# A change to a kernel

A Trainium2 kernel in raw Bass. Each change is traced through the code before it is run; then its result is given, and at the end why.

## The inputs

From the reference program:

~~~python
kernel_name = 'mk_gnn_preln_d1_gnn_r8_ac0864'
_drawn_inputs = setup_inputs
def setup_inputs(seed: int=0):
    np.random.seed(seed)
    _w = jnp.asarray
    def _rec_inputs():
        import jax
        import jax.numpy as jnp
        _gk = jax.random.key(seed)
        x = -0.0005121 + 1.001 * jax.random.normal(jax.random.fold_in(_gk, 1), (12500, 64), jnp.float32)
        src = jax.random.randint(jax.random.fold_in(_gk, 2), (200000,), 0, 12500, jnp.int32)
        dst = jnp.minimum((12500 * jax.random.uniform(jax.random.fold_in(_gk, 3), (200000,)) ** 2.0).astype(jnp.int32), 99999)
        _o = jnp.argsort(dst, stable=True)
        src = src[_o]
        dst = dst[_o]
        return (x, src, dst)
    x, src, dst = _rec_inputs()
    def _L0_gnn_setup():
        import jax, jax.numpy as jnp
        import numpy as np
        N_NODES = 6250
        N_EDGES = 100000
        D_FEAT = 64
        D_HID = 128
        key = jax.random.key(seed)
        k_hid, k_w1, k_w2, k_src, k_dst = jax.random.split(key, 5)
        hid = jax.random.normal(k_hid, (N_NODES, D_FEAT), dtype=jnp.float32)
        W1 = jax.random.normal(k_w1, (2 * D_FEAT, D_HID), dtype=jnp.float32) * (1.0 / np.sqrt(2 * D_FEAT))
        b1 = jnp.zeros((D_HID,), dtype=jnp.float32)
        W2 = jax.random.normal(k_w2, (D_HID, D_FEAT), dtype=jnp.float32) * (1.0 / np.sqrt(D_HID))
        b2 = jnp.zeros((D_FEAT,), dtype=jnp.float32)
        src_idx = jax.random.randint(k_src, (N_EDGES,), 0, N_NODES, dtype=jnp.int64 if jax.config.jax_enable_x64 else jnp.int32)
        dst_idx = jax.random.randint(k_dst, (N_EDGES,), 0, N_NODES, dtype=jnp.int64 if jax.config.jax_enable_x64 else jnp.int32)
        return {'hid': hid, 'W1': W1, 'b1': b1, 'W2': W2, 'b2': b2, 'src_idx': src_idx, 'dst_idx': dst_idx}
    _L0_gnn_all = _L0_gnn_setup()
    _L0_gnn_in = {k: v for k, v in _L0_gnn_all.items() if k in ('W1', 'b1', 'W2', 'b2')}
    del _L0_gnn_all
    return {'x': x, 'src': src, 'dst': dst, 'L0_gnn_W1': _L0_gnn_in['W1'], 'L0_gnn_b1': _L0_gnn_in['b1'], 'L0_gnn_W2': _L0_gnn_in['W2'], 'L0_gnn_b2': _L0_gnn_in['b2']}
def setup_inputs(seed=0):
    import zlib
    import numpy as np
    out = dict(_drawn_inputs(seed))
    spreads = {'L0_gnn_b1': (0.0, 0.1), 'L0_gnn_b2': (0.0, 0.1)}
    factors = {}
    for name, (base, spread) in spreads.items():
        noise = np.random.default_rng([zlib.crc32(name.encode()), seed]).standard_normal(out[name].shape)
        drawn = base * np.exp(spread * noise) if base else spread * noise
        out[name] = jnp.asarray(drawn.astype(out[name].dtype))
    for name, factor in factors.items():
        out[name] = (out[name] * factor).astype(out[name].dtype)
    return out
~~~

## The kernel

This version passes the check below. Parts that the changes do not touch are left out, as marked.

~~~python
import math
from contextlib import ExitStack
import concourse.bass as bass
from concourse import mybir
F32 = mybir.dt.float32
BF16 = mybir.dt.bfloat16
I32 = mybir.dt.int32
ALU = mybir.AluOpType
U16 = mybir.dt.uint16
ACT = mybir.ActivationFunctionType
AX = mybir.AxisListType
NODES, FEAT, HID, EDGES = 12500, 64, 128, 200000
# ... lines 13 to 23 left out
QUADS = -(-EDGES // QE)
# ... lines 25 to 28 left out
RAW, RAW_A = 10, 6
SLOTS, RING = 36, 26
AHEAD_LEAST, AHEAD_STEP = 8, 48
WINDOWS = 8
COUNTS = 16
Q0 = 26
COUPLES = -(-(QUADS - Q0) // 2)
GROUP_SIZES = ((126, 4), (320, 2), (QT * 128, 1))
def groups():
    first, sizes = Q0, []
    for to, size in GROUP_SIZES:
# ... lines 40 to 44 left out
GROUP = [None] * Q0 + [i for i, quads in enumerate(GROUPS) for _ in quads]
def couple(m):
    return range(Q0 + 2 * m, min(Q0 + 2 * m + 2, QUADS))
def couple_of(n):
    return (n - Q0) // 2
# ... lines 50 to 55 left out
BLOCK = [k for m in range(COUPLES) for k, groups_k in enumerate(BLOCKS) if GROUP[Q0 + 2 * m] in groups_k]
BLOCK_END = [couple_of(GROUPS[groups_k[-1]][-1]) for groups_k in BLOCKS]
PARTS = [sorted({GROUP[n] for n in couple(m)}) for m in range(COUPLES)]
def parts_to(m):
    return sum(len(p) for p in PARTS[:m])
# ... lines 61 to 82 left out
DENSE = max(near(n)[-1] for n in range(Q0)) + 1
NC = 4 * Q0
# ... lines 85 to 87 left out
TALLIES = [(i, 4 * n + c) for i in range(DGROUPS) for n in range(Q0) for c in range(4)
# ... lines 89 to 101 left out
PRODUCT_ROUND = tally_round(len(TALLIES) - 1) + 7
# ... lines 103 to 105 left out
SPREAD_FROM = PRODUCT_ROUND
MEMBER_FROM = PRODUCT_ROUND
# ... lines 108 to 119 left out
assert DENSE <= BT * NP and MEAN_AT_OF[0] < COUPLES
# ... lines 121 to 125 left out
def gnn_kernel(nc, x, src, dst, W1, b1, W2, b2, out):
    p_table = nc.dram_tensor("p_table", [NODES, HID], F32).ap()
    q_table = nc.dram_tensor("q_table", [NODES + WIN, HID], F32).ap()
# ... lines 129 to 131 left out
    with ctx:
# ... lines 133 to 138 left out
        ident = sb("ident", [128, 128])
# ... lines 140 to 143 left out
        w1 = sb("w1", [128, 2, 2, HID])
        b1_all = sb("b1_all", [NP, HID])
        w2 = sb("w2", [HID, FEAT])
# ... lines 147 to 151 left out
        r_two, r_diff, r_var, r_rstd, r_shift = (
            sb(n, [128, 4 * RAW]) for n in ("r_two", "r_diff", "r_var", "r_rstd", "r_shift"))
# ... lines 154 to 159 left out
        sums_u = sb("sums_u", [HID, 2, 2 * WIN])
        raw_stats = sums_u[:, :, :].rearrange("p k w -> p (k w)")[:, 0:24 * RAW].rearrange("p (j s) -> p j s", s=6)
# ... lines 162 to 179 left out
        idx_raw = sb("idx_raw", [128, 4 * RAW], I32)
# ... lines 181 to 184 left out
        g = sb("g", [128, SLOTS, 4 * HID])
        slots = g[:, :, :].rearrange("p k c -> p (k c)")
        P_AT, UNIT_COLS = RAW * 512, 2 * UNIT * HID
        HT_AT = SLOTS * 512 - PAIRS * NP
        RAW_AT = HT_AT - 4 * RAW * FEAT
# ... lines 190 to 192 left out
        raw_h = slots[:, RAW_AT:RAW_AT + 4 * RAW * FEAT].rearrange("p (j f) -> p j f", f=FEAT)
# ... lines 194 to 203 left out
        p_rows = above_ring(3072, 1024, F32).rearrange("p (j h) -> p j h", h=HID)
# ... lines 205 to 216 left out
        qw = [(work if k < 4 else w1_flat)[:, HID * (k % 4):HID * (k % 4 + 1)] for k in range(WINDOWS)]
# ... lines 218 to 242 left out
        raw_scaled, raw_h_done, raw_psum, raw_turned, raw_p_psum, raw_p_done = sems(
            "raw_scaled raw_h_done raw_psum raw_turned raw_p_psum raw_p_done")
# ... lines 245 to 251 left out
        gathered = [sem(f"gathered{k}") for k in range(RING // 2)]
        rel_out = sem("rel_out")
        rows_there = [sem(f"rows_there{k}") for k in range(2)]
        window_in = [sem(f"window_in{k}") for k in range(WINDOWS)]
        spread_done, zq_done, z_done, r_done, u_psum, u_copied, v_psum, v_done = sems(
            "spread_done zq_done z_done r_done u_psum u_copied v_psum v_done")
# ... lines 258 to 265 left out
        windows_shifted, windows_counted, rows_in, rows_used, m_made, m_turned, counted, item_done, all_added = sems(
            "windows_shifted windows_counted rows_in rows_used m_made m_turned counted item_done all_added")
        w_loaded, m_spread, q_spread, z_made, r_made, u_made, u_moved, v_made = \
            window_in[0], spread_done, zq_done, z_done, r_done, u_psum, u_copied, v_psum
# ... lines 270 to 284 left out
        def chunks_of(n):
            return CHUNKS - 4 * n if n == QUADS - 1 else 4
# ... lines 287 to 294 left out
        def slot(n):
            return (n - Q0) % RING
        def fars_to(m):
            return max(m - SPREAD_FROM, 0) + max(m - MEMBER_FROM, 0)
        def chunks_in(m):
            return sum(chunks_of(n) for n in couple(m))
        def rows_of_p(m):
            k = slot(Q0 + 2 * m)
            return g[:, k:k + 2, :].rearrange("p k c -> p (k c)")[:, 0:HID * chunks_in(m)]
        def rows_landed(m):
            rounds, k = divmod(m, RING // 2)
            return 128 * (rounds - (2 * k < RAW)) + 16 * chunks_in(m)
# ... lines 307 to 321 left out
        def first_rows_in(eng):
            eng.wait_ge(raw_p_done, RAW)
            for k in range(RAW // 2, RING // 2):
                eng.wait_ge(gathered[k], 128)
        def items(eng, per_quad, per_window, after=None):
# ... lines 327 to 340 left out
        def _(sp):
# ... lines 342 to 350 left out
            sp.dma_start(idx_raw[:, :].rearrange("p (n c) -> p n c", c=4),
                         src[Q0 * QE:(Q0 + RAW) * QE].rearrange("(n p c) -> p n c", p=128, c=4)).then_inc(idx_in, 16)
# ... lines 353 to 359 left out
            def store_units(table, stage, staged, stored):
                for u in range(UNITS):
                    b = slice(UNIT * u, UNIT * u + unit_pairs(u))
                    rows = stage[u % STAGES].rearrange("p (b h) -> p b h", h=2 * HID)[:, 0:unit_pairs(u), :]
# ... lines 364 to 384 left out
            def load_window(i, first):
                k = i % WINDOWS
                if i >= WINDOWS:
                    sp.wait_ge(zq_done, couple_of(GROUPS[i - WINDOWS][-1]) + 1)
                sp.dma_start(qw[k], q_table[bass.ds(first, WIN), :]).then_inc(window_in[k], 16)
            def load_rows(j):
                if j >= 2:
                    sp.wait_ge(spread_done, parts_to(2 * (j - 1)))
                sp.dma_start(rows_of[j % 2], rel_table[Q0 + 4 * j:Q0 + 4 * j + 4, :]
# ... lines 394 to 419 left out
            def dense(m):
                if m == TALLY_ROUND - 3:
                    sp.dma_start(q_dense, q_table[0:DENSE, :]).then_inc(q_dense_in, 16)
                for i in range(DGROUPS):
                    if m == tally_round(TALLY_LAST[i]) + 6:
                        store_tallies(i)
                if m == PRODUCT_ROUND:
                    load_p_rows(0)
                for k, d in products_in(m - 2):
                    load_tallies(DENSE * k + d, k, d)
                for k in range(1, SPANS):
                    if m == SPAN_FIRST[k - 1] + 4:
                        load_p_rows(k)
            def fast():
                stores = 0
                sp.wait_ge(rel_out, 16)
                for m in range(COUPLES):
                    if m % 2 == 0:
                        load_rows(m // 2)
                    for n in couple(m):
                        if (n - Q0) % 8 == 0:
                            firsts = first_nodes(sp, n)
                        if n == GROUPS[GROUP[n]][0]:
                            load_window(GROUP[n], firsts[(n - Q0) % 8])
                    dense(m)
# ... lines 445 to 450 left out
            def general():
                def load_general(n, j, m):
# ... lines 453 to 455 left out
                    sp.dma_start(qw[0], q_table[bass.ds(at, WIN), :]).then_inc(w_loaded, 16)
# ... lines 457 to 462 left out
        def _(pool):
            nc.gpsimd.memset(ident[:, :], 0.0).then_inc(idents, 1)
            pool.wait_ge(idents, 1)
            nc.gpsimd.affine_select(out=ident[:, :], in_=ident[:, :], compare_op=ALU.not_equal, fill=1.0,
# ... lines 467 to 474 left out
            for n in range(RAW):
# ... lines 476 to 481 left out
            def gather(n):
                r = n - Q0
                if r == RAW or n % 128 == 0:
                    pool.wait_ge(src_table, n // 128 + 1)
                if r == RAW_SLOT:
                    pool.wait_ge(raw_psum, RAW // 2)
# ... lines 488 to 492 left out
                for j in range(chunks_of(n)):
                    nc.gpsimd.indirect_dma_start(
                        out=g[:, slot(n), j * HID:(j + 1) * HID], out_offset=None, in_=p_table,
                        in_offset=bass.IndirectOffsetOnAxis(ap=src_e[:, 4 * n + j:4 * n + j + 1], axis=0))\
                        .then_inc(gathered[slot(n) // 2], 16)
            def fast():
                for n in range(Q0 + RING, QUADS):
                    gather(n)
            def general():
                first_rows_in(pool)
                pool.wait_ge(src_table, QT)
                for n in range(QUADS):
                    pool.wait_ge(rows_used, n + 1)
                    for j in range(4):
                        nc.gpsimd.indirect_dma_start(
                            out=g[:, 0, j * HID:(j + 1) * HID], out_offset=None, in_=p_table,
                            in_offset=bass.IndirectOffsetOnAxis(ap=src_e[:, 4 * n + j:4 * n + j + 1], axis=0))\
                            .then_inc(rows_in, 16)
            for n in range(Q0 + RAW, Q0 + RING):
# ... lines 512 to 514 left out
        def _(act):
# ... lines 516 to 520 left out
            act.dma_start(b1_all[:, :], b1.rearrange("(o h) -> o h", o=1).to_broadcast([NP, HID])).then_inc(b1_in, 16)
# ... lines 522 to 536 left out
            def ht_of(u):
                b = slice(UNIT * u, UNIT * u + unit_pairs(u))
                act.wait_ge(ht_psum, u + 1)
                nc.scalar.activation(ht[:, b, :], h_bank[u % 2][:, 0:NP * unit_pairs(u)]
                                     .rearrange("p (b n) -> p b n", n=NP), ACT.Relu).then_inc(ht_done, 1)
# ... lines 542 to 554 left out
                    load_root(LOADS.index(u + 1))
                ht_of(u)
                if u:
                    p_of(u - 1)
                if u == 9:
                    src_of(0, bank[6])
            p_of(UNITS - 1)
            def raw_t_of(r):
                act.wait_ge(raw_psum, r + 1)
                if r >= 2:
                    act.wait_ge(raw_p_psum, 2 * (r - 1))
                nc.scalar.activation(raw_t[:, r % 2, :, :], h_bank[r % 2][:, :].rearrange("p (k e) -> p k e", k=4),
                                     ACT.Relu).then_inc(raw_turned, 1)
            def raw_p_of(n):
                act.wait_ge(raw_p_psum, n + 1)
                nc.scalar.copy(g[:, n, :], bank[6 + n % 2][:, :]).then_inc(raw_p_done, 1)
            root_of(len(LOADS) - 1, 128, r_var[:, 0:4 * RAW_A])
            for r in range(RAW // 2):
                raw_t_of(r)
                if 2 * (r + 1) == RAW_A:
                    root_of(len(LOADS), 128, r_var[:, 4 * RAW_A:4 * RAW])
                raw_p_of(2 * r)
                raw_p_of(2 * r + 1)
            for t in range(1, QT):
                src_of(t, bank[6 + t % 2])
            no_sums(ZERO_ACT[1], ACOLS)
            act.wait_ge(dst_psum, QT)
            act.wait_ge(row_table, QT)
            no_sums(0, 2 * NE)
            def spread_of(m):
                act.wait_ge(rows_there[m // 2 % 2], 16 * (m // 4 + 1))
                at, w = 2 * QE * (m % 2), 128 * chunks_in(m)
                nc.scalar.activation(spreads[m % 2][:, 0:w], rows_of[m // 2 % 2][:, at:at + w], ACT.Abs,
                                     bias=rows_f[:, :], scale=-1.0).then_inc(far_done, 1)
                act.wait_ge(far_done, fars_to(m) + 1)
                at = 0
                for k, i in enumerate(PARTS[m]):
                    w = 128 * sum(chunks_of(n) for n in couple(m) if GROUP[n] == i)
                    j = (parts_to(m) + k) % COUNTS
                    to = spreads[m % 2][:, at:at + w]
                    nc.scalar.activation(to, to, ACT.Relu, bias=1.0, scale=-1.0, accum_out=count[:, j:j + 1])\
                        .then_inc(spread_done, 1)
                    at += w
            def members_of(m):
                act.wait_ge(u_psum, m - 1)
                for c in range(8):
                    last = nc.scalar.activation(member[:, m % 2, c, :], columns[:, :], ACT.Abs,
                                                bias=rel_e[:, NC + 8 * m + c:NC + 8 * m + c + 1], scale=-1.0)
                last.then_inc(far_done, 1)
                act.wait_ge(far_done, fars_to(m + 1))
                to = member[:, m % 2, :, :]
# ... lines 606 to 612 stand in the diff
                nc.scalar.copy(sums_u[:, k % 2, 0:w], u_bank[k % 2][:, 0:w]).then_inc(u_copied, 1)
            def far_low_of(p):
                if p >= TALLY_PLACES:
                    act.wait_ge(tallied, p - TALLY_PLACES + 1)
                j = TALLIES[p][1]
                nc.scalar.activation(low_hot[p % TALLY_PLACES], low_digits, ACT.Abs, bias=low_key[:, j:j + 1], scale=1.0)\
                    .then_inc(far_low_done, 1)
            def low_hot_of(p):
                act.wait_ge(far_low_done, p + 1)
                nc.scalar.activation(low_hot[p % TALLY_PLACES], low_hot[p % TALLY_PLACES], ACT.Relu, bias=1.0, scale=-1.0)\
                    .then_inc(low_hot_done, 1)
            def stage_tallies(i):
                act.wait_ge(tally_psum, i + 1)
                if i:
                    act.wait_ge(tally_out, 16 * i)
                nc.scalar.activation(tally_stage, tally_bank[i % 2][0:125, :], ACT.Copy,
                                     accum_out=edges_d[:, i:i + 1]).then_inc(tally_staged, 1)
            def dense(m):
                if m == TALLY_ROUND:
                    act.wait_ge(edge_keys, 10)
                    act.wait_ge(q_dense_psum, 1)
                for i in range(DGROUPS):
                    if m == tally_round(TALLY_LAST[i]) + 2:
                        stage_tallies(i)
                of = tallies(m)
                for p in of[0:1]:
                    far_low_of(p)
                for p in of:
                    if p + 1 in of:
                        far_low_of(p + 1)
                    low_hot_of(p)
            def fast():
                act.wait_ge(dst_table, QT)
                for m in range(COUPLES + 1):
                    if SPREAD_FROM <= m + 1 < COUPLES:
                        spread_of(m + 1)
                    if m < COUPLES:
# ... lines 650 to 652 left out
                    if MEMBER_FROM <= m + 1 < COUPLES:
                        members_of(m + 1)
                    dense(m)
            def general():
                first_rows_in(act)
                def window_general(n, j, m):
# ... lines 659 to 661 left out
                    nc.scalar.activation(g[:, 2, :], g[:, 1, :], ACT.Relu).then_inc(r_made, 1)
# ... lines 663 to 667 left out
        def _(dve):
# ... lines 669 to 674 left out
            nc.vector.tensor_copy(fold[:, :], ident[0:FEAT + 1, 0:FEAT + 1]).then_inc(fold_done, 1)
            nc.vector.memset(sums[:, ZERO_DVE[0]:ZERO_DVE[1]], 0.0).then_inc(v_zero, 1)
            def squares_of(n, st, a_two, a_diff, a_var):
                dve.wait_ge(stats_done, n + 1)
                nc.vector.tensor_tensor(a_two, st[:, :, 1], st[:, :, 4], ALU.add).then_inc(two_done, 1)
                nc.vector.tensor_tensor(a_diff, st[:, :, 1], st[:, :, 4], ALU.subtract).then_inc(diff_done, 1)
                nc.vector.tensor_tensor(a_var, st[:, :, 2], st[:, :, 5], ALU.add).then_inc(var_done, 1)
# ... lines 682 to 685 left out
                nc.vector.tensor_tensor(a_var, a_var, a_diff, ALU.add).then_inc(m2_done, 1)
# ... lines 687 to 704 left out
            def normalise(u):
# ... lines 706 to 709 left out
                for i in range(2 * unit_pairs(u)):
                    t = 2 * UNIT * u + i
                    last = nc.vector.tensor_scalar(hs[:, u % HS, i, :], xs[:, t, :], rstd[:, t:t + 1],
                                                   shift_n[:, t:t + 1], ALU.mult, ALU.add)
# ... lines 714 to 725 left out
            def raw_scales(n, at, to):
# ... lines 727 to 738 left out
                nc.vector.tensor_tensor(rows, rows, r_shift[:, s].unsqueeze(2).to_broadcast([128, 4 * (to - at), FEAT]),
                                        ALU.add).then_inc(raw_h_done, 1)
            def q_of(u):
# ... lines 742 to 744 left out
                for m in range(banks_of(u)):
                    nc.vector.tensor_tensor(q_stage[u % STAGES][:, 512 * m:512 * (m + 1)]
                                            .rearrange("p (t h) -> p t h", h=HID),
                                            rows_bank[(UNITS + u) % 2][m][0:NP, :].rearrange("p (t h) -> p t h", h=HID),
                                            b1_all[:, :].unsqueeze(1).to_broadcast([NP, 4, HID]),
                                            ALU.add).then_inc(q_staged, 1)
# ... lines 751 to 753 left out
            for u in range(UNITS):
                q_of(u)
                if u == 6:
                    raw_scales(len(LOADS), RAW_A, RAW)
# ... lines 758 to 767 left out
            for t in range(QT):
                nc.vector.tensor_scalar(limit[:, t:t + 1], rows_f[:, :], float(128 * t - LATE), 0.0,
                                        ALU.add, ALU.max).then_inc(limit_done, 1)
# ... lines 771 to 778 left out
            first = Q0
            nc.vector.memset(base[:, 0:Q0], 0.0).then_inc(base_done, 1)
# ... lines 781 to 789 left out
            for t in range(QT):
                nc.vector.scalar_tensor_tensor(diagonal[:, t, :], base[:, 128 * t:128 * (t + 1)], 1.0, ident[:, :],
# ... lines 792 to 796 left out
            nc.vector.scalar_tensor_tensor(worst[:, :], early[:, :], float(WIN), span[:, :],
                                           ALU.mult, ALU.add).then_inc(worst_done, 1)
            edge, below, above = limit[0:Q0, 0:1], early[0:Q0, 0:1], early[0:Q0, 1:2]
            dve.wait_ge(worst_done, 1)
            nc.vector.tensor_scalar(edge, rows_f[0:Q0, :], -BEFORE, 0.0, ALU.add, ALU.max).then_inc(dense_range, 1)
# ... lines 802 to 804 left out
            nc.vector.scalar_tensor_tensor(below, low[0:Q0, 0:1], 1.0, edge, ALU.add, ALU.is_lt).then_inc(dense_range, 1)
            dve.wait_ge(dense_range, 3)
            nc.vector.tensor_scalar(edge, rows_f[0:Q0, :], AFTER, 0.0, ALU.add, ALU.max).then_inc(dense_range, 1)
            dve.wait_ge(dense_range, 4)
            nc.vector.scalar_tensor_tensor(edge, edge, RISE, edge, ALU.mult, ALU.mult).then_inc(dense_range, 1)
            dve.wait_ge(dense_range, 5)
            nc.vector.tensor_tensor(above, edge, high[0:Q0, 0:1], ALU.is_lt).then_inc(dense_range, 1)
            dve.wait_ge(dense_range, 6)
            nc.vector.tensor_tensor(below, below, above, ALU.add).then_inc(dense_range, 1)
            dve.wait_ge(dense_range, 7)
            nc.vector.scalar_tensor_tensor(worst[0:Q0, 0:1], below, float(WIN), worst[0:Q0, 0:1],
                                           ALU.mult, ALU.add).then_inc(worst_done, 1)
            for t in range(QT):
                nc.vector.tensor_scalar(rel_q[:, t, :].rearrange("q (c e) -> q c e", c=4), edges_of(dst_f, t),
                                        low_group[:, t:t + 1], FAR, ALU.subtract, ALU.min).then_inc(row_table, 1)
            dve.wait_ge(span_psum, 2)
            nc.vector.tensor_copy(worst_i[:, :], bank[2][0:1, :]).then_inc(worst_done_i, 1)
            dve.wait_ge(worst_done_i, 1)
            nc.vector.tensor_reduce(widest[:, :], worst_i[:, 0:QUADS], AX.X, ALU.max).then_inc(widest_done, 1)
            nc.vector.tensor_copy(spans_i[:, :], bank[1][0:1, :]).then_inc(span_done_i, 1)
            nc.vector.tensor_copy(base_i[:, :], base[0:1, :]).then_inc(windows, 1)
            for t in range(QT):
                dve.wait_ge(dst_psum, t + 1)
                w = base[:, 128 * t:128 * (t + 1)].rearrange("e (o q) -> e o q", o=1)
                nc.vector.tensor_tensor(columns_of(rel_e, t), tile_of(bank[t % 2]), w.to_broadcast([128, 4, 128]),
                                        ALU.subtract).then_inc(dst_table, 1)
            dve.wait_ge(src_table, QT)
            nc.vector.tensor_copy(columns_p, columns[:, :]).then_inc(columns_done, 1)
# ... lines 833 to 838 stand in the diff
                    w = 128 * sum(chunks_of(n) for n in couple(m) if GROUP[n] == i)
                    row = 2 * QE * (m % 2) + at
                    j = (parts_to(m) + k) % COUNTS
                    nc.vector.tensor_scalar(spreads[m % 2][:, at:at + w], rows_of[m // 2 % 2][:, row:row + w], rows_f[:, :],
                                            0.0, ALU.is_equal, ALU.add, accum_out=count[:, j:j + 1]).then_inc(spread_done, 1)
                    at += w
            def members_of(m):
                if m >= 2:
                    dve.wait_ge(u_psum, m - 1)
# ... lines 848 to 862 stand in the diff
                    if j:
                        dve.wait_ge(v_done, groups_to(k) + j)
                    v = sums[:, bass.ds(firsts[(GROUPS[i][0] - Q0) % 8], WIN)]
                    nc.vector.tensor_tensor(v, v, v_bank[:, WIN * j:WIN * (j + 1)], ALU.add).then_inc(v_done, 1)
            def means(i):
                b, k = ORDER[i], i % 2
                dve.wait_ge(o_psum, i + 1)
                if i >= 2:
                    dve.wait_ge(mean_done, i - 1)
                nc.vector.tensor_scalar(most[:, k, :], o[:, :, FEAT], 1.0, None, ALU.max).then_inc(most_done, 1)
                dve.wait_ge(most_done, i + 1)
                nc.vector.reciprocal(inverse[:, k, :], most[:, k, :]).then_inc(inverse_done, 1)
                dve.wait_ge(inverse_done, i + 1)
                for j in range(BT):
                    t = BT * b + j
                    last = nc.vector.scalar_tensor_tensor(xs[:, t, :], o[:, j, 0:FEAT], inverse[:, k, j:j + 1],
                                                          xs[:, t, :], ALU.mult, ALU.add)
                last.then_inc(mean_done, 1)
            def edge_keys_of():
                nc.vector.tensor_scalar(digit_i.bitcast(I32), src_e[:, 0:NC], 9, None, ALU.arith_shift_right)\
                    .then_inc(edge_keys, 1)
                dve.wait_ge(edge_keys, 1)
                nc.vector.tensor_copy(digit, digit_i.bitcast(I32)).then_inc(edge_keys, 1)
                nc.vector.tensor_copy(src_of_edge, src_e[:, 0:NC]).then_inc(edge_keys, 1)
                dve.wait_ge(edge_keys, 3)
                nc.vector.scalar_tensor_tensor(high_key, rel_e[:, 0:NC], float(HIGH_DIGITS), digit, ALU.mult, ALU.add)\
# ... lines 889 to 891 left out
                for k in range(4):
                    nc.vector.tensor_scalar(low_digits[:, 128 * k:128 * (k + 1)], columns[:, :], float(128 * k), None, ALU.add)\
                        .then_inc(edge_keys, 1)
                nc.vector.tensor_reduce(of_node, ident[0:125, 0:125].rearrange("p (j a) -> p j a", a=HIGH_DIGITS), AX.X, ALU.add)\
                    .then_inc(edge_keys, 1)
            def high_hot_of(p):
# ... lines 898 to 902 left out
                nc.vector.tensor_scalar(high_hot[p % TALLY_PLACES], columns_p[:, 0:125], high_key[:, j:j + 1],
                                        float(-PER_GROUP * HIGH_DIGITS * i), ALU.subtract, ALU.is_equal).then_inc(high_hot_done, 1)
# ... lines 905 to 911 left out
            def dense(m):
                if m == TALLY_ROUND - 2:
                    edge_keys_of()
                if m == TALLY_ROUND:
                    dve.wait_ge(q_dense_psum, 1)
                    nc.vector.tensor_scalar(minus_q, tally_bank[1][:, 0:DENSE], -1.0, None, ALU.mult).then_inc(minus_q_done, 1)
                    dve.wait_ge(minus_q_done, 1)
                for k, d in products_in(m):
                    product_of(DENSE * k + d, k, d)
                if m == PRODUCT_LAST + 1:
                    dve.wait_ge(product_done, SPANS * DENSE)
                    nc.vector.tensor_reduce(added, parts_d, AX.X, ALU.add).then_inc(added_done, 1)
                    dve.wait_ge(edges_psum, 1)
                    nc.vector.tensor_tensor(by_count, minus_q, tally_bank[0][:, 0:DENSE], ALU.mult).then_inc(added_done, 1)
                    dve.wait_ge(added_done, 2)
                    nc.vector.tensor_tensor(by_count, added, by_count, ALU.subtract).then_inc(added_done, 1)
                if m == PRODUCT_LAST + 2:
                    dve.wait_ge(v_dense_psum, 1)
                    dve.wait_ge(v_done, groups_to(BLOCK[m - 2]))
                    nc.vector.tensor_tensor(sums[:, 0:DENSE], sums[:, 0:DENSE], tally_bank[1][0:FEAT + 1, 0:DENSE], ALU.add)\
                        .then_inc(dense_added, 1)
            def fast():
                spread_of(0)
                dve.wait_ge(dst_table, QT)
                dve.wait_ge(columns_done, 1)
                dve.wait_ge(windows, 1)
                dve.wait_ge(v_zero, 4)
                for m in range(COUPLES + 4):
                    if m + 1 < min(SPREAD_FROM, COUPLES):
                        spread_of(m + 1)
                    if m < COUPLES:
                        if m < MEMBER_FROM:
                            if m - 1 in MEAN_AT:
                                dve.wait_ge(o_psum, MEAN_AT.index(m - 1) + 1)
# ... lines 946 to 952 stand in the diff
                            firsts = first_nodes(dve, Q0 + 2 * (m - 2))
                        k = BLOCK[m - 2]
                        if m - 2 == BLOCK_END[k]:
                            add_sums(k, firsts)
                    for i in range(BATCHES):
                        if MEAN_AT[i] + 1 == m:
                            means(i)
            def general():
                first_rows_in(dve)
                dve.wait_ge(dst_table, QT)
                dve.wait_ge(span_done_i, 1)
                nc.vector.tensor_scalar(windows_of[:, :], spans_i[:, :], WIN.bit_length() - 1, None,
                                        ALU.arith_shift_right).then_inc(windows_shifted, 1)
                dve.wait_ge(windows_shifted, 1)
                nc.vector.tensor_scalar(windows_of[:, :], windows_of[:, :], 1, None, ALU.add)\
                    .then_inc(windows_counted, 1)
                dve.wait_ge(v_zero, 4)
                dve.sem_inc(item_done, 1)
                dve.sem_inc(rows_used, 1)
                def window_general(n, j, m):
                    low_n = dve.value_load(base_i[0:1, bass.ds(n, 1)], min_val=0, max_val=NODES - 1)
                    at = window_start(dve, low_n, j)
                    v = sums[:, bass.ds(at, WIN)]
                    gathers = dve.to_reg((n + 1) * 64)
                    dve.wait_ge(item_done, m)
                    for k in range(4):
                        last = nc.vector.tensor_scalar(member[:, 0, k, :], columns[:, :], shift[:, bass.ds(j, 1)],
                                                       rel_e[:, bass.ds(n * 4 + k, 1)], ALU.add, ALU.is_equal)
                    last.then_inc(m_made, 1)
                    dve.wait_ge(m_spread, m)
                    nc.vector.tensor_reduce(count[:, 0:1], spreads[0][:, 0:QE], AX.X, ALU.add).then_inc(counted, 1)
                    dve.wait_ge(q_spread, m)
                    dve.wait_ge(rows_in, gathers)
                    nc.vector.tensor_tensor(g[:, 1, :], bank[0][:, :], g[:, 0, :], ALU.add).then_inc(z_made, 1)
                    dve.wait_ge(v_made, m)
                    nc.vector.tensor_tensor(v, v, v_bank[:, 0:WIN], ALU.add).then_inc(item_done, 1)
# ... lines 989 to 996 left out
        def _(pe):
            def turn_edges(table, t, to, psum):
                e = edges_of(table, t)
                for c in range(4):
                    last = nc.tensor.transpose(to[:, 128 * c:128 * (c + 1)], e[:, c, :], ident[:, :])
                last.then_inc(psum, 1)
            def transpose_h(u):
# ... lines 1004 to 1006 left out
                for i in range(unit_pairs(u)):
                    last = nc.tensor.transpose(h_bank[u % 2][:, NP * i:NP * (i + 1)],
                                               hs[:, u % HS, 2 * i:2 * i + 2, :].rearrange("p t f -> p (t f)"),
                                               ident[0:NP, 0:NP])
                last.then_inc(ht_psum, 1)
            def products(u, half, psum, to):
                for i in range(unit_pairs(u)):
                    last = nc.tensor.matmul(to[i // 2][0:NP, 2 * HID * (i % 2):2 * HID * (i % 2 + 1)],
# ... lines 1015 to 1035 left out
            def turn_raw(r):
# ... lines 1037 to 1041 left out
                for k in range(4):
                    j = 8 * r + 2 * k
                    last = nc.tensor.transpose(h_bank[r % 2][:, 128 * k:128 * (k + 1)],
                                               raw_h[:, j:j + 2, :].rearrange("p j f -> p (j f)"), ident[:, :])
                last.then_inc(raw_psum, 1)
            def products_raw(n):
# ... lines 1048 to 1050 left out
                else:
                    pe.wait_ge(raw_p_done, n - 1)
# ... lines 1053 to 1058 left out
            for r in range(RAW // 2):
# ... lines 1060 to 1065 left out
            pe.wait_ge(raw_p_done, RAW)
# ... lines 1067 to 1070 left out
            pe.wait_ge(low_done, 1)
            pe.wait_ge(raw_turned, RAW // 2)
            for t in range(QT):
                last = nc.tensor.matmul(bank[0][:, 128 * t:128 * (t + 1)], low[:, t:t + 1].to_broadcast([128, 128]),
                                        ident[:, :], start=True, stop=True)
            last.then_inc(base_psum, 1)
            pe.wait_ge(span_done, 1)
            pe.wait_ge(worst_done, 2)
            pe.wait_ge(q_staged, banks_to(UNITS))
            for of, to in ((span, bank[1]), (worst, bank[2])):
                for t in range(QT):
                    last = nc.tensor.matmul(to[0:1, 128 * t:128 * (t + 1)], of[:, t:t + 1], ident[:, :],
                                            start=True, stop=True)
                last.then_inc(span_psum, 1)
            pe.wait_ge(dst_cast, 1)
            pe.wait_ge(base_done, 1 + len(GROUP_SIZES))
            turn_edges(dst_f, 0, bank[0], dst_psum)
            pe.wait_ge(span_done_i, 1)
            turn_edges(dst_f, 1, bank[1], dst_psum)
            for t in range(2, QT):
                pe.wait_ge(dst_table, t - 1)
                turn_edges(dst_f, t, bank[t % 2], dst_psum)
            pe.wait_ge(w2_in, 16)
            pe.wait_ge(b2_in, 16)
            pe.wait_ge(dst_table, QT)
            pe.wait_ge(src_table, QT)
            pe.wait_ge(worst_done_i, 1)
# ... lines 1098 to 1104 stand in the diff
                        pe.wait_ge(window_in[i % WINDOWS], 16 * (i // WINDOWS + 1))
# ... lines 1106 to 1115 stand in the diff
                    at = WIN * BLOCKS[k].index(i)
                    for c in range(chunks_of(n)):
                        last = nc.tensor.matmul(u_bank[k % 2][:, at:at + WIN], g[:, slot(n), HID * c:HID * (c + 1)],
                                                member[:, m % 2, 4 * (n % 2) + c, :], start=n == GROUPS[i][0] and c == 0,
                                                stop=n == GROUPS[i][-1] and c == chunks_of(n) - 1)
                last.then_inc(u_psum, 1)
            def turn_counts(parts, at):
                for j in parts:
                    nc.tensor.matmul(v_bank[FEAT:FEAT + 1, at:at + WIN], count[:, j % COUNTS:j % COUNTS + 1], ident[:, :],
                                     start=j == parts[0], stop=j == parts[-1])
            def times_w2(k):
                if k:
                    pe.wait_ge(v_done, groups_to(k))
                for j, i in enumerate(BLOCKS[k]):
                    parts = [parts_to(m) + p for m in range(COUPLES) for p, of in enumerate(PARTS[m]) if of == i]
                    turn_counts(parts, WIN * j)
                w = WIN * len(BLOCKS[k])
                pe.wait_ge(u_copied, k + 1)
                nc.tensor.matmul(v_bank[0:FEAT, 0:w], w2[:, :], sums_u[:, k % 2, 0:w],
                                 start=True, stop=True).then_inc(v_psum, 1)
            def turn_sums(i):
                b = ORDER[i]
                if i:
                    pe.wait_ge(mean_done, i)
                for j in range(BT):
                    t = BT * b + j
                    first = 2 * NP * (t // 2) + t % 2
# ... lines 1143 to 1160 left out
            def turn_p(k):
# ... lines 1162 to 1166 left out
                for j in range(-(-span_of(k) // 128)):
                    rows = min(128, span_of(k) - 128 * j)
                    last = nc.tensor.transpose(turned[:, 128 * j:128 * j + rows], p_rows[0:rows, j, :], ident[0:rows, 0:rows])
                last.then_inc(turned_done, 1)
            def dense(m):
                if m == TALLY_ROUND - 1:
                    pe.wait_ge(q_dense_in, 16)
                    nc.tensor.transpose(tally_bank[1][:, 0:DENSE], q_dense, ident[0:DENSE, 0:DENSE]).then_inc(q_dense_psum, 1)
                for p in tallies(m - 1):
                    tally(p)
                for k in range(SPANS):
                    if m == SPAN_FIRST[k] - 1:
                        turn_p(k)
                if m == PRODUCT_LAST:
                    pe.wait_ge(product_done, SPANS * DENSE)
                    pe.wait_ge(edge_keys, 10)
                    for i in range(DGROUPS):
                        at, to = PER_GROUP * i, min(PER_GROUP * (i + 1), DENSE)
                        last = nc.tensor.matmul(tally_bank[0][:, at:to], edges_d[:, i:i + 1].to_broadcast([125, 128]),
                                                of_node[:, 0:to - at], start=True, stop=True)
                    last.then_inc(edges_psum, 1)
                if m == PRODUCT_LAST + 1:
                    pe.wait_ge(added_done, 3)
                    for i in range(DGROUPS):
                        at, to = PER_GROUP * i, min(PER_GROUP * (i + 1), DENSE)
                        nc.tensor.matmul(tally_bank[1][FEAT:FEAT + 1, at:to], edges_d[:, i:i + 1], of_node[:, 0:to - at],
                                         start=True, stop=True)
                    nc.tensor.matmul(tally_bank[1][0:FEAT, 0:DENSE], w2[:, :], by_count, start=True, stop=True)\
                        .then_inc(v_dense_psum, 1)
# ... lines 1196 to 1208 stand in the diff
                            if ORDER[i] == 0:
                                pe.wait_ge(dense_added, 1)
                            turn_sums(i)
            def general():
                def window_general(n, j, m):
                    loads = pe.to_reg(m * 16)
                    pe.wait_ge(m_made, m)
                    for c in range(4):
                        last = nc.tensor.transpose(turn_bank[:, 128 * c:128 * (c + 1)], member[:, 0, c, :], ident[:, :])
                    last.then_inc(m_turned, 1)
                    pe.wait_ge(m_spread, m)
                    pe.wait_ge(w_loaded, loads)
                    for c in range(4):
                        last = nc.tensor.matmul(bank[0][:, HID * c:HID * (c + 1)], spreads[0][:, 128 * c:128 * (c + 1)],
                                                qw[0], start=True, stop=True)
                    last.then_inc(q_spread, 1)
                    pe.wait_ge(r_made, m)
                    for c in range(4):
                        last = nc.tensor.matmul(u_bank[0][:, 0:WIN], g[:, 2, HID * c:HID * (c + 1)], member[:, 0, c, :],
                                                start=c == 0, stop=c == 3)
                    last.then_inc(u_made, 1)
                    pe.wait_ge(counted, m)
                    turn_counts(range(1), 0)
                    pe.wait_ge(u_moved, m)
                    nc.tensor.matmul(v_bank[0:FEAT, 0:WIN], w2[:, :], sums_u[:, 0, 0:WIN],
                                     start=True, stop=True).then_inc(v_made, 1)
                items(pe, None, window_general)
# ... lines 1236 to 1255 left out
~~~

## The check

Each version is built for the chip and then run in the instruction-level simulator with its race detector on. The run must end, and the outputs must be finite and agree with the reference within bounds. A version can fail by a data race, a semaphore race, a deadlock, NaN or inf, wrong values, a read of memory that it has not written, or a refusal by the build. The simulator fills memory that was never written with NaN and refuses most reads of bytes that still belong to an earlier tile.

## Change 1, to the kernel above

~~~diff
--- before.py
+++ after.py
@@ -606,7 +606,7 @@
                 nc.scalar.activation(to, to, ACT.Relu, bias=1.0, scale=-1.0)
             def relu(m):
                 act.wait_ge(z_done, m + 1)
-                nc.scalar.activation(rows_of_p(m), rows_of_p(m), ACT.Relu).then_inc(r_done, 1)
+                nc.scalar.activation(rows_of_p(m), z[:, 0:HID * chunks_in(m)], ACT.Relu).then_inc(r_done, 1)
             def copy_sums(k):
                 w = WIN * len(BLOCKS[k])
                 act.wait_ge(u_psum, BLOCK_END[k] + 1)
@@ -833,6 +833,8 @@
             for k in range(STAGES):
                 dve.wait_ge(q_out[k], all_out(k))
             def spread_of(m):
+                if m >= 2:
+                    dve.wait_ge(zq_done, m - 1)
                 dve.wait_ge(rows_there[m // 2 % 2], 16 * (m // 4 + 1))
                 at = 0
                 for k, i in enumerate(PARTS[m]):
@@ -848,15 +850,7 @@
                 nc.vector.tensor_tensor(member[:, m % 2, :, :],
                                         columns_p.unsqueeze(1).to_broadcast([128, 8, WIN]),
                                         rel_e[:, NC + 8 * m:NC + 8 * m + 8].unsqueeze(2).to_broadcast([128, 8, WIN]),
-                                        ALU.is_equal)
-            def add_rows(m):
-                dve.wait_ge(zq_done, m + 1)
-                if 2 * m < RAW:
-                    dve.wait_ge(raw_p_done, 2 * m + 2)
-                else:
-                    dve.wait_ge(gathered[slot(Q0 + 2 * m) // 2], rows_landed(m))
-                nc.vector.tensor_tensor(rows_of_p(m), z[:, 0:HID * chunks_in(m)], rows_of_p(m), ALU.add)\
-                    .then_inc(z_done, 1)
+                                        ALU.is_equal).then_inc(m_made, 1)
             def add_sums(k, firsts):
                 dve.wait_ge(v_psum, k + 1)
                 for j, i in enumerate(BLOCKS[k]):
@@ -946,7 +940,6 @@
                             members_of(m)
                         for p in tallies(m):
                             high_hot_of(p)
-                        add_rows(m)
                         dense(m)
                     if 2 <= m < COUPLES + 2:
                         if (m - 2) % 4 == 0:
@@ -1098,7 +1091,7 @@
             def spread_q(m):
                 pe.wait_ge(spread_done, parts_to(m + 1))
                 if m:
-                    pe.wait_ge(z_done, m)
+                    pe.wait_ge(r_done, m)
                 for n in couple(m):
                     i = GROUP[n]
                     if n == GROUPS[i][0]:
@@ -1106,10 +1099,22 @@
                     for c in range(chunks_of(n)):
                         at = 512 * (n % 2) + 128 * c
                         last = nc.tensor.matmul(z[:, at:at + HID], spreads[m % 2][:, at:at + 128],
-                                                qw[i % WINDOWS], start=True, stop=True)
+                                                qw[i % WINDOWS], start=c == 0, stop=False)
                 last.then_inc(zq_done, 1)
+            def add_rows(m):
+                if 2 * m < RAW:
+                    pe.wait_ge(raw_p_done, 2 * m + 2)
+                else:
+                    pe.wait_ge(gathered[slot(Q0 + 2 * m) // 2], rows_landed(m))
+                for n in couple(m):
+                    w = HID * chunks_of(n)
+                    last = nc.tensor.matmul(z[:, 512 * (n % 2):512 * (n % 2) + w], ident[:, :], g[:, slot(n), 0:w],
+                                            start=False, stop=True)
+                last.then_inc(z_done, 1)
             def sum_edges(m):
                 pe.wait_ge(r_done, m + 1)
+                if m < MEMBER_FROM:
+                    pe.wait_ge(m_made, m + 1)
                 k = BLOCK[m]
                 for n in couple(m):
                     i = GROUP[n]
@@ -1196,13 +1201,15 @@
             def fast():
                 spread_q(0)
                 for m in range(COUPLES + 3):
+                    if m < COUPLES:
+                        add_rows(m)
                     if 2 <= m < COUPLES + 2 and m - 2 == BLOCK_END[BLOCK[m - 2]]:
                         times_w2(BLOCK[m - 2])
-                    if 1 <= m <= COUPLES:
-                        sum_edges(m - 1)
+                    dense(m)
                     if m + 1 < COUPLES:
                         spread_q(m + 1)
-                    dense(m)
+                    if m < COUPLES:
+                        sum_edges(m)
                     for i in range(BATCHES):
                         if MEAN_AT[i] == m:
                             pe.wait_ge(v_done, groups_to(MEAN_BLOCK[ORDER[i]] + 1))
~~~

### Trace

1. The diff, hunk by hunk.
- ACT `relu(m)`: the input becomes `z` (PSUM); the output stays `rows_of_p(m)` in `g`; it waits `z_done` and increments `r_done`.
- DVE `spread_of(m)`: new wait `zq_done >= m - 1` for m >= 2; it writes `spreads[m % 2]` and `count`.
- DVE `members_of(m)`: now increments `m_made`. DVE `add_rows` is removed, with its waits on `zq_done`, `raw_p_done` and `gathered` and its `z_done` increment.
- DVE `fast`: the call of `add_rows(m)` goes.
- PE `spread_q`: waits `r_done >= m` in place of `z_done`; flags become `start=c == 0, stop=False`.
- PE `add_rows`: new identity matmuls from `g` into `z`, incrementing `z_done`. PE `sum_edges`: new `m_made` wait below `MEMBER_FROM`.
- PE `fast`: order becomes add_rows(m), times_w2, dense(m), spread_q(m+1), sum_edges(m).

2. Does the accumulation in `z` give q + p? For m = 0, n = 26 goes to columns 0..511 and n = 27 to 512..1023. The c = 0 matmul has start and clears the bank's written bits. Chunks 1..3 find clear bits and overwrite; then `start=False` over 512 columns finds all bits set and adds, as the Trainium skill's PSUM page states. `ident` transposed is itself, so the product is `g[:, slot(n), 0:w]`. QUADS = 391 and COUPLES = 183, so the last couple has only n = 390, with three chunks. There w = 384, and relu reads `z[:, 0:384]`. The values agree.

3. Can PE write `z` while ACT reads it? `relu(m)` starts at `z_done >= m + 1`, given by the last identity matmul; matmuls complete in program order. The next writer is spread_q(m+1), which waits `r_done >= m + 1`. Closed. The in-place overwrite of `g` by relu also follows `z_done`, after PE has read `g`.

4. Are the rows in `g` there for PE? For m = 0 the wait is `raw_p_done >= 2`. At m = 5 it is `gathered[5] >= 128`. At m = 13, rounds = 1 and k = 0, and `rows_landed` gives 128*(1-1)+128 = 128. These are the removed DVE waits, moved to the new reader.

5. Can `member` be read early or overwritten? DVE increments `m_made` once for each m below `MEMBER_FROM`, and `sum_edges(m)` waits for m + 1. The rewrite waits `u_psum >= m - 1`, which is sum_edges(m-2), the last reader of that half. For ACT rounds, `relu(m)` follows `members_of(m)` on a strict FIFO queue, and sum_edges waits `r_done >= m + 1`. No early read is found.

6. `u_bank` and `sums_u` under the earlier sum_edges: with one-couple blocks, sum_edges(m) writes block k = BLOCK[m] after times_w2 of block k-2, which waited `u_copied >= k - 1`. That copy was the last reader of `u_bank[k % 2]`. copy_sums(k) waits for sum_edges at the end of block k, which follows times_w2(k-2), the last reader of `sums_u[:, k % 2]`. ACT may now copy one u bank while PE writes the other. The lines that place `u_bank` are left out, so its physical bank separation stays unsettled.

7. Is there a wait cycle? In round m, add_rows needs only landed rows and lets ACT run relu(m). ACT's preceding spread_of(m+1) needs rows from SP. spread_q(m+1) needs that spread and `r_done`; sum_edges(m) needs `m_made`, from DVE round m. DVE there waits `u_psum >= m - 1` (sum_edges(m-2)) and `zq_done >= m` (spread_q(m-1)). Both are issued by PE in round m-2. What the printed parts of PE dense(m) use, mainly tallies of round m-1 or products of DVE round m, does not need PE's later spread_q(m+1). No cycle appears in the printed lines.

8. `spreads` reuse in DVE rounds: `spread_of(2)` waits `zq_done >= 1`, which is spread_q(0), the last reader of half 0. In ACT rounds, relu(m-2) has waited `z_done >= m - 1`; PE's add_rows(m-2) comes after spread_q(m-2). The buffer's write-after-read closes in both cases.

9. The removed DVE `add_rows` also carried DVE progress into `z_done`. Who relied on that? `spread_done` has two producers: DVE `spread_of` below S = SPREAD_FROM, ACT `spread_of` from S on. PE counts them together with `pe.wait_ge(spread_done, parts_to(m + 1))`. All DVE increments must therefore precede ACT's first.

10. Before the change: DVE called spread_of(S-1) in round S-2, then add_rows(S-2), whose increment took `z_done` to S-1. ACT waited for S-1 in relu(S-2), and only then, at the top of round S-1, called spread_of(S). The handover was ordered.

11. After the change: `z_done = S - 1` comes from PE add_rows(S-2). Before it PE has passed spread_q(S-2), whose wait is parts_to(S-1) and covers spreads only through S-2. The wait for the spread of S-1 is in spread_q(S-1), later in the same PE round than add_rows(S-2). So ACT can pass relu(S-2) while DVE spread_of(S-1) has not incremented.

12. Does another ACT wait restore that order? `rows_there` for S comes from load_rows(S//2), which waits at most parts_to(S-2) for even S, parts_to(S-3) for odd S. It covers no spread of S-1. A copy_sums between reaches sum_edges(S-3) and `m_made >= S - 2`, DVE round S-3, whose members_of precedes the spread_of(S-1) call of round S-2. `dense(S-2)` on ACT adds none: S is `tally_round(len(TALLIES) - 1) + 7`, past the last tallies and past stage_tallies at +2. ACT's members_of(S) comes only in round S-1, after spread_of(S). `far_done` is ACT's own semaphore. The left-out lines 650 to 652 stand beside relu; a copy_sums there is covered above, anything else is not guessed at.

13. Consequence with counts: let parts_to(S-1) = A and parts_to(S) = A + d. PE spread_q(S-1) waits for A + d. DVE spread_of(S-1) owes d increments, and ACT spread_of(S) can now supply increments to the same semaphore with nothing between them. The wait can be met by ACT while DVE is still writing `spreads[(S-1) % 2]` and `count`. SP's load_rows, which counts the same semaphore, has the same weakness. The new DVE wait on `zq_done` does not help: it holds DVE back and does not hold ACT.

14. Weighing: arithmetic, z reuse, row arrival and member hand-off close. The handover of `spread_done` from DVE to ACT at round SPREAD_FROM does not: two engines' increments are unordered and a PE wait can be met by either. The data race on `spreads` follows from that ambiguity, so the semaphore race ranks first. DVE may usually be early enough in time, but a detector that follows ordering should report it. The physical placement of `u_bank` is a lesser, unseen risk. Forecast: failure as a semaphore race.

Verdict before the run: it fails with a semaphore race (chance of passing: 14 in 100).

### Result

The version failed with a semaphore race.

~~~text
SemaphoreRace: Activation (I-14748) increments semaphore 202:spread_done from 52 to 53 and is not ordered after SP (I-656)'s wait for it >= 52, which can be met by DVE (I-18891) (incremented it to 52) and also by this update: on hardware the wait may pass after either.
~~~

## Trying a fix

Steps 9 to 13 found it: the Activation update 52 to 53 is ACT's first `spread_done` increment, DVE's 52 being `parts_to(SPREAD_FROM)`. SP's wait for 52 is the `load_rows` case. One wait in ACT's first `spread_of` restores the handover for SP and PE alike.

~~~diff
--- before.py
+++ after.py
@@ -583,4 +583,6 @@
             no_sums(0, 2 * NE)
             def spread_of(m):
+                if m == SPREAD_FROM:
+                    act.wait_ge(spread_done, parts_to(m))
                 act.wait_ge(rows_there[m // 2 % 2], 16 * (m // 4 + 1))
                 at, w = 2 * QE * (m % 2), 128 * chunks_in(m)
~~~

Only DVE can supply the count in the new wait, so every ACT increment follows the increments that SP and PE count. DVE reaches that spread at the top of its round `SPREAD_FROM - 2` and needs `zq_done >= SPREAD_FROM - 2`, which PE gives earlier, so no cycle appears. The remaining risk is a hidden second fault: the placement of `u_bank`, or another order that the removed DVE `add_rows` carried in left-out lines. Chance of passing: 80 in 100.

The patched version passed the check.

The pass confirms that the one wait orders the handover of `spread_done` and that no second fault shows in the simulator; the patched version was not run on a chip. It cures the fault: ACT waits once, at `SPREAD_FROM`, for DVE's last spread. It gives up only the overlap of ACT's first spread with that one and keeps the rest of the change.

## Why change 1 failed

A semaphore that one engine counts first and another later needs an order at the handover, for every wait that the later engine's increments could help to meet in place of the first engine's. By the message and the passing run, the second engine's increments must follow either the wait or the increments that it counts. Before the change, `z_done` from DVE's `add_rows` gave the latter.

A chip could be harmed (not run). The Trainium skill's architecture page states that engines run in parallel and synchronize only through semaphores. If DVE lags, SP may reload the `rows_of` half that DVE is reading, and PE may be released onto unfinished `spreads`.

The trace in hindsight. The forecast was right. Steps 9 to 13 decided it and hold. The trace put PE's `spread_q` wait first and gave SP's `load_rows` as having "the same weakness"; the message names SP. With A + d = 52 both waits ask for the same value.

Steps 6, 7 and 12 leaned in part on left-out lines: the placement of `u_bank`, parts of the round bodies, and the call beside `relu`. The pass of the patched version supports the first two in the simulator only, and the message confirms that nothing in the third restored the order. The patched version keeps the `u_bank` overlap of step 6.

To carry over. When a change moves an increment to another engine, check what else it ordered: above all, whether a semaphore that one engine counts first and another later still has its handover ordered, for every wait that the later engine's increments could help to meet in place of the first engine's.
